# A change to a kernel

A Trainium2 kernel in raw Bass. Each change is traced through the code before it is run; then its result is given, and at the end why.

## The inputs

From the reference program:

~~~python
kernel_name = 'mk_gnn_ffn_d1_gnn_r8_68f33d'
~~~

The reference program's inputs, by name, type and shape:

~~~text
x: float32 [6250, 256]
src: int32 [106250]
dst: int32 [106250]
edge_weight: float32 [106250]
L0_gnn_W: float32 [256, 256]
L0_gnn_a1: float32 [256, 1]
L0_gnn_a2: float32 [256, 1]
L0_ffn_W_fx: float32 [256, 512]
L0_ffn_b_fx: float32 [512]
L0_ffn_W_x: float32 [256, 512]
L0_ffn_b_x: float32 [512]
L0_ffn_W_slice: float32 [64, 64]
L0_ffn_b_slice: float32 [64]
L0_ffn_W_q: float32 [64, 64]
L0_ffn_W_k: float32 [64, 64]
L0_ffn_W_v: float32 [64, 64]
L0_ffn_W_out: float32 [512, 256]
L0_ffn_b_out: float32 [256]
L0_ffn_temperature: float32 [1, 8, 1, 1]
~~~

## The kernel

This version passes the check below. Parts that the changes do not touch are left out, as marked.

~~~python
import numpy as np
from contextlib import ExitStack
import concourse.bass as bass
from concourse import mybir
F32 = mybir.dt.float32
BF16 = mybir.dt.bfloat16
I32 = mybir.dt.int32
U8 = mybir.dt.uint8
ALU = mybir.AluOpType
ACT = mybir.ActivationFunctionType
AX = mybir.AxisListType
P = 128
N = 6250
F = 256
E = 106250
NB = -(-N // P)
TAIL = N - (NB - 1) * P
# ... lines 18 to 24 stand in the diff
NT1 = NB * HEAD
TS = TL - 2 - HEAD
TQ = TS + 2
# ... lines 28 to 42 stand in the diff
FIRST = 7
GB = 8
STARTS = (G1 + 1, 12)
NPAIR = -(-NB // 2)
assert FIRST + G1 * PER >= NPAIR + 3
WG = 3
H = 8
G = 64
D = 64
HG = H * G
NP2 = H // 2
GW = F + 1
# ... lines 55 to 59 left out
ds = bass.ds
class Chain:
    def __init__(self, eng, sem):
        self.eng, self.sem, self.n, self.loop, self.per = eng, sem, 0, 0, 0
# ... lines 64 to 73 left out
def build(nc, x, src, dst, ew, W, a1, a2, W_fx, b_fx, W_x, b_x, W_slice, b_slice, W_q, W_k, W_v,
          W_out, b_out, temp, out, gtab, srt, ovs):
    with ExitStack() as ctx:
        def sb(name, shape, dt=F32):
            return ctx.enter_context(nc.sbuf_tensor(name, shape, dt))
        def sem(name):
            return ctx.enter_context(nc.semaphore(name))
        bank = [ctx.enter_context(nc.psum_tensor(f"bank{i}", [P, 512], F32)) for i in range(8)]
        res = sb("res", [P, NB, F])
        big = sb("big", [P, 4 * NB * P])
# ... lines 84 to 88 left out
        rows_t = sb("rows", [P, RW])
        rows = rows_t[:, 0:SL * GW].rearrange("p (u w) -> p u w", w=GW)
        S_t = sb("S", [P, SW])
        S = S_t[:, 0:(SL + 1) * P].rearrange("p (u r) -> p u r", r=P)
        class Carve:
            def __init__(self, t, at, end):
                self.t, self.at, self.end = t, at, end
            def __call__(self, n, dt=F32):
                v = self.t[:, self.at:self.at + n]
                self.at += n
                assert self.at <= self.end
                return v if dt == F32 else v.bitcast(dt)
        carve = Carve(big, NB * GW, 4 * NB * P)
        rowi = carve(EC, I32)
        coli = carve(EC, I32)
        packew = carve(2 * EC)
        packf, ewf = packew[:, 0:EC], packew[:, EC:2 * EC]
        hif = carve(EC)
        hib = carve(EC // 2, BF16)
        rankf = carve(EC)
        slotf = carve(EC)
        scan = carve(EC)
        sloti = carve(EC, I32)
        tmpi = carve(EC, I32)
        zeros = carve(LL // P)
        cnt, ntf, ctf, base = carve(NB), carve(NB), carve(NB), carve(NB)
        nti = carve(NB, I32)
        first = carve(NB)
        limit = carve(NB)
# ... lines 118 to 123 stand in the diff
        lower = carve(P)
        carve = Carve(rows_t, 2056 + 1024, RW)
        bxc3 = carve(3 * NP2).rearrange("p (c i) -> p c i", i=3)
        lg = sb("lg", [P, 2, HG])
        carve = Carve(lg[:, :, :].rearrange("p k n -> p (k n)"), 0, 2 * HG)
        lowerb = carve(P // 2, BF16)
        identb = carve(P // 2, BF16)
        iotab = carve(P // 2, BF16)
        iota1 = carve(P)
        ring1 = carve(NT1, I32)
# ... lines 134 to 153 stand in the diff
        firstd = carve(1)
# ... lines 155 to 167 stand in the diff
        ge = carve(OV)
        orec = carve(2)
        oreci = carve(1, I32)
        oidx = carve(1, I32)
        olo = carve(2, I32)
        olof = carve(1)
        orow = carve(GW)
        oS = carve(P)
        carve = Carve(S_t, 0, SW)
# ... lines 177 to 182 stand in the diff
        Wfx = carve(2 * HG).rearrange("p (k n) -> p k n", k=2)
        Wo = carve(NP2 * F).rearrange("p (c f) -> p c f", f=F)
        Pm = carve(NP2 * F).rearrange("p (c f) -> p c f", f=F)
        bfx = carve(HG)[0:1, :]
        nbT = carve(HG)[0:1, :]
        bob = carve(F)[0:G, :]
        W3 = carve(3 * P).rearrange("p (i n) -> p i n", n=P)
        carve = Carve(S_t, 0, SW)
        stg = carve(2 * HG).rearrange("p (k n) -> p k n", k=2)
        ot = carve(2 * F).rearrange("p (k f) -> p k f", k=2)
        iota = sb("iota", [P, P])
        iotap = sb("iotap", [P, 1])
        ident = sb("ident", [P, P])
# ... lines 196 to 209 left out
        novi = sb("novi", [1, 1], I32)
        slowi = sb("slowi", [1, 1], I32)
        neededi = sb("neededi", [1, 4, NB], I32)
# ... lines 213 to 218 stand in the diff
        bc = sb("bc", [P, 11])
# ... lines 220 to 259 left out
        s_zdma = sem("s_zdma")
# ... lines 261 to 271 left out
        s_ctc = sem("s_ctc")
# ... lines 273 to 279 stand in the diff
        s_tot = sem("s_tot")
        s_idx0 = sem("s_idx0")
        s_g1 = sem("s_g1")
# ... lines 283 to 288 stand in the diff
        s_out = sem("s_out")
# ... lines 290 to 302 left out
        s_orec = sem("s_orec")
# ... lines 304 to 325 left out
        s_gd = [sem(f"s_gd{k}") for k in range(GB)]
# ... lines 327 to 330 left out
        s_row = [sem(f"s_row{u}") for u in range(SL)]
# ... lines 332 to 340 left out
        s_seg = sem("s_seg")
# ... lines 342 to 381 left out
        LAST = NB - 1
        def turn(n):
            return n % SL
        def turns(n):
            return n // SL + 1
        def before(n):
# ... lines 388 to 393 stand in the diff
            return (b * TS + u) // RING + 1 + (NT1 + SL - 1 - slot(b, u)) // SL
        MARKS = (3, 7, TS, TQ - 1)
        def order(b, u):
            return NT1 + b * len(MARKS) + sum(u > m for m in MARKS)
        def done(b, u):
            return order(b, u) + 1
# ... lines 400 to 460 left out
        def _(sp):
            sp.wait_ge(s_clear, 1)
            for t, a in ((rowi, src), (coli, dst), (ewf, ew)):
                sp.dma_start(t[:, 0:ECOL], a[0:P * ECOL].rearrange("(p j) -> p j", p=P)).then_inc(s_edge, 16)
                sp.dma_start(t[0:EREST, ECOL:ECOL + 1],
                             a[P * ECOL:E].rearrange("(p j) -> p j", j=1)).then_inc(s_edge, 16)
# ... lines 467 to 474 stand in the diff
                sp.dma_start(res[:, lo:hi, :], x[lo * P:hi * P, :].rearrange("(b p) f -> p b f", p=P)).then_inc(s_x[k], 16)
            sp.dma_start(res[0:TAIL, LAST, :], x[LAST * P:N, :]).then_inc(s_x[1], 16)
            def store_g(b, k):
                sp.wait_ge(s_gt, b + 1)
                sp.dma_start(gtab[ds(b * P, P), :], Gt[:, k, :]).then_inc(s_gd[k], 16)
# ... lines 480 to 489 left out
            sp.wait_ge(s_run, 32 * G1)
# ... lines 491 to 498 left out
            with sp.If_ne(slow, 0):
                for k in range(len(KS) + 1):
                    sp.wait_ge(s_list[k], 32)
                for k in range(2):
                    sp.dma_start(srt[k * LL:(k + 1) * LL, :].rearrange("(p t) o -> p (t o)", p=P), zeros).then_inc(s_zdma, 16)
                for k in range(2):
                    sp.wait_ge(s_scat[k], 32 * EC // 2)
            def lists(lo, hi, sem):
                for k in range(2):
                    d = srec[:, k, NT1 + lo * TQ:NT1 + hi * TQ].rearrange("p (b t) -> p b t", t=TQ)
                    a = srt[k * LL + lo * PB:k * LL + hi * PB, :].rearrange("(b q) o -> b (q o)", q=PB)[:, HEAD * P:TL * P]
                    sp.dma_start(d[:, :, 0:TS], a[:, 0:TS * P].rearrange("b (p t) -> p b t", t=TS)).then_inc(sem, 16)
                    for u in range(TS, TQ):
# ... lines 512 to 517 stand in the diff
            with sp.If_ne(slow, 0):
                sp.wait_ge(s_nov, 1)
                nov = sp.value_load(novi[0:1, 0:1], min_val=1, max_val=OV)
# ... lines 521 to 527 stand in the diff
            sp.sem_inc(s_free, 1)
            def load_ov(b, k, start=False):
# ... lines 530 to 537 stand in the diff
                    lists(8 * CH, NB, s_srec[3])
            sp.wait_ge(s_ev, NB)
# ... lines 540 to 542 left out
            def store_o(b, k, n=P):
                sp.wait_ge(s_os, b + 1)
                sp.dma_start(out[ds(b * P, n), :], ot[0:n, k, :]).then_inc(s_od[k], 16)
# ... lines 546 to 552 left out
        def _(pool):
            pool.iota(iota[:, :], pattern=[[1, P]], base=0, channel_multiplier=0,
# ... lines 555 to 561 stand in the diff
            pool.memset(ones[:, :], 1.0).then_inc(s_const, 1)
            pool.memset(ones3[:, :], 1.0).then_inc(s_const, 1)
            def send(g, h):
                k = g % 2
                if g == 0 and h == 0:
                    pool.wait_ge(s_zdma, 32)
# ... lines 568 to 575 left out
            def fetch1(lo, hi):
                for n in range(lo, hi):
# ... lines 578 to 580 left out
                    if n % WG == 0 and n >= SL:
                        pool.wait_ge(s_seg, before(min(n + WG, NT1) - 1))
# ... lines 583 to 604 left out
            for k in range(GB):
                pool.wait_ge(s_gd[k], 16 * len(range(k, NB, GB)))
# ... lines 607 to 621 left out
            def scatter(i, k, start=False):
                for n, t in enumerate((packf, ewf)):
# ... lines 624 to 630 left out
                    pool.tensor_copy(ring_r[:, k, :], t[:, ds((i * 2 + k) * U, U)]).then_inc(s_stage, 1)
# ... lines 632 to 637 left out
            with pool.If_ne(slow, 0):
                pool.wait_ge(s_zdma, 64)
# ... lines 640 to 645 left out
            with pool.If_ne(slow, 0):
# ... lines 647 to 651 left out
                with pool.Fori(0, nov) as t:
                    pool.wait_ge(s_oidx, t + 1)
                    pool.sem_inc(s_tick, 1)
                    pool.indirect_dma_start(
                        orow, None, gtab[:, :], bass.IndirectOffsetOnAxis(ap=oidx, axis=0)).then_inc(s_orow, 16)
# ... lines 657 to 661 left out
            def gather(b):
# ... lines 663 to 669 left out
                for u in range(TS):
                    if freed(b, u) > seen[0]:
                        seen[0] = freed(b, u)
                        pool.wait_ge(s_seg, seen[0])
# ... lines 674 to 678 left out
                with pool.If_ne(more, 0):
                    pool.wait_ge(s_seg, freed(b, TS))
                    pool.sem_inc(s_tick, 1)
                    tile(TS, s_more)
                with pool.If_ne(most, 0):
                    pool.wait_ge(s_seg, freed(b, TS + 1))
                    pool.sem_inc(s_tick, 1)
                    tile(TS + 1, s_most)
            for b in range(NB):
                gather(b)
        @block.vector
# ... lines 690 to 696 stand in the diff
            v.memset(res[:, LAST, :], 0.0).then_inc(s_clear, 1)
# ... lines 698 to 705 left out
            step(v.tensor_copy(iotab, iota[:, :]))
            step(v.tensor_tensor(tri, iotab[:, 0:HC].unsqueeze(2).broadcast_to([P, HC, HC]),
                                 iotab[:, 0:HC].unsqueeze(1).broadcast_to([P, HC, HC]), ALU.is_gt))
            v.tensor_scalar(tri, tri, -1.0, None, ALU.mult)
# ... lines 710 to 717 stand in the diff
            step(v.tensor_copy(startb[0:VB, 0, :], firstd[0:VB, :].broadcast_to([VB, 2])))
# ... lines 719 to 746 stand in the diff
                for i, t in enumerate((packf, ewf)):
# ... lines 748 to 766 stand in the diff
                dve.wait_ge(s_quad, g + 1)
                step(v.tensor_reduce(at, quad_at(g).rearrange("p (q j) -> p j q", j=GC), AX.X, ALU.add))
                if g > G1 + 1:
                    v.tensor_copy(rankf[:, g * GC:(g + 1) * GC], rank2)
            def hot(g, h):
# ... lines 772 to 774 left out
                v.tensor_tensor(hot_s[h], r.unsqueeze(2).broadcast_to([P, HC, RUN]),
                                iota1[:, 0:RUN].unsqueeze(1).broadcast_to([P, HC, RUN]), ALU.is_equal).then_inc(s_hs, 1)
# ... lines 777 to 788 left out
            def gate(p):
# ... lines 790 to 795 left out
                v.scalar_tensor_tensor(sm[:, 0:n, q + 2:q + 3], sm[:, 0:n, q:q + 1], 1.0,
                                       std[:, bs[0]:bs[0] + n].unsqueeze(2), ALU.add, ALU.mult).then_inc(s_g1, 1)
                for b in bs:
                    if b >= GB:
                        dve.wait_ge(s_gd[b % GB], b // GB * 16)
# ... lines 801 to 815 left out
            lookup(0)
# ... lines 817 to 822 stand in the diff
            for h in range(2):
# ... lines 824 to 837 left out
            v.tensor_tensor(bxr.rearrange("p (h g) -> p h g", g=G),
                            bank[3][0:3, :].rearrange("p (h g) -> p h g", g=G),
                            bsr[:, :].unsqueeze(1).broadcast_to([3, H, G]), ALU.add).then_inc(s_wxd, 1)
            def bias():
# ... lines 842 to 849 left out
                v.scalar_tensor_tensor(P3[:, :], bxr, pick[:, 2:3], bxf, ALU.mult, ALU.add).then_inc(s_p3, 1)
# ... lines 851 to 892 left out
            def decode(r, low, ring, rows_, n):
# ... lines 894 to 896 left out
                v.tensor_scalar(ring, r, 7, None, ALU.logical_shift_right).then_inc(s_idx, 1)
# ... lines 898 to 901 left out
            def select1(ns):
                for n in ns:
                    if n >= SL:
                        dve.wait_ge(s_seg, before(n))
                    v.tensor_scalar(S[:, turn(n), :], iota[:, :], lof1[:, n:n + 1], srec[:, 1, n:n + 1],
                                    ALU.is_equal, ALU.mult).then_inc(s_S, 1)
            for g in range(1, NG):
                tiles = share(g, SLAG) if g >= G1 else [()] * 4
                if g == G1 + 1:
# ... lines 911 to 917 stand in the diff
                if g + 1 < NG:
# ... lines 919 to 957 left out
            v.tensor_scalar(part[0:NB, 4:5], bank[2][0:NB, 0:1], edge(TL - 2, NB), None, ALU.is_gt).then_inc(s_long, 1)
# ... lines 959 to 973 left out
            with dve.If_ne(slow, 0):
                gstep = Chain(dve, s_gen)
                dve.wait_ge(s_run, 32 * NG)
                dve.wait_ge(s_seg, NT1)
# ... lines 978 to 992 left out
                gstep(v.tensor_scalar(ntf[:, :], bank[0][:, 64:64 + NB], float(-TQ * P), 0.0, ALU.add, ALU.max))
                gstep(v.tensor_scalar(nti[:, :], ntf[:, :], float(P - 1), None, ALU.add))
                gstep(v.tensor_scalar(nti[:, :], nti[:, :], 7, None, ALU.logical_shift_right))
# ... lines 996 to 1002 stand in the diff
                v.tensor_scalar(novi[:, :], ctf[0:1, NB - 1:NB], 1.0, None, ALU.max).then_inc(s_nov, 1)
                dve.wait_ge(s_nov, 1)
                with dve.Fori(0, NB) as b:
                    gstep.enter(b, 0, 6)
# ... lines 1007 to 1014 left out
                v.tensor_copy(sloti, slotf).then_inc(s_slot, 1)
            with dve.If_ne(slow, 0):
# ... lines 1017 to 1023 left out
                v.tensor_scalar(ge[0:NB, :], iota_t[0:NB, :], ctcol[:, 0:1], None, ALU.is_ge).then_inc(s_ge, 1)
# ... lines 1025 to 1034 left out
                with dve.Fori(0, nov) as t:
                    dve.wait_ge(s_orec, t * 32 + 32)
                    v.tensor_copy(oreci, orec[:, 0:1]).then_inc(s_oS, 1)
                    dve.wait_ge(s_oS, t * 4 + 1)
                    v.tensor_scalar(oidx, oreci, 7, None, ALU.logical_shift_right).then_inc(s_oidx, 1)
                    v.tensor_scalar(olo[:, 0:1], oreci, P - 1, None, ALU.bitwise_and).then_inc(s_oS, 1)
# ... lines 1041 to 1043 left out
                    v.tensor_scalar(oS, iota[:, :], olof, orec[:, 1:2], ALU.is_equal, ALU.mult).then_inc(s_oS, 1)
                    off = dve.value_load(offi[0:1, ds(t, 1)], min_val=0, max_val=LAST * GW)
                    dve.wait_ge(s_oseg, t + 1)
                    v.tensor_tensor(accf[:, ds(off, GW)], accf[:, ds(off, GW)], bank[0][:, 0:GW], ALU.add).then_inc(s_oadd, 1)
# ... lines 1048 to 1055 left out
            def select(b, lo, hi):
                for u in range(lo, hi):
                    n = (b % CH) * TQ + u
                    if S_freed(b, u):
                        dve.wait_ge(s_seg, S_freed(b, u))
                    v.tensor_scalar(S[:, S_slot(b, u), :], iota[:, :], lof[:, b // CH % 2, n:n + 1],
                                    srec[:, 1, NT1 + b * TQ + u:NT1 + b * TQ + u + 1], ALU.is_equal, ALU.mult).then_inc(s_S, 1)
            def feat(b):
                return res[:, ds(b, 1), :].rearrange("p o f -> p (o f)")
            def take(b):
                k = b % 2
                dve.wait_ge(s_seg, done(b, TQ - 1))
                dve.wait_ge(s_ov[k], 16 * (b // 2 + 1))
                v.tensor_tensor(ag[:, :], bank[k][:, 0:GW], ovr[:, k, :], ALU.add).then_inc(s_ev, 1)
# ... lines 1070 to 1077 left out
            def shift(b):
                if b >= 2:
                    dve.wait_ge(*summed(b - 2))
                v.tensor_tensor(heads(lg[:, b % 2, :]), heads(bank[4][:, :]),
                                hm[:, 0, :].unsqueeze(2).broadcast_to([P, H, G]), ALU.subtract).then_inc(s_ls, 1)
            def weights(b):
# ... lines 1084 to 1087 left out
                v.tensor_tensor(w, w, hm[:, 2, :].unsqueeze(2).broadcast_to([P, H, G]), ALU.mult).then_inc(s_sw, 1)
            def gnn(b):
# ... lines 1090 to 1112 left out
                if b < LAST - 1:
                    select(b + 2, 0, 5)
                dve.wait_ge(s_rs0, b + 1)
                step(v.scalar_tensor_tensor(col(NW), col(VA), col(RS), col(RS), ALU.mult, ALU.mult))
# ... lines 1117 to 1126 stand in the diff
            for b in range(NB):
                take(b)
# ... lines 1129 to 1177 left out
            v.tensor_tensor(al[:, :, :], sc, nrm[:, 0, :].unsqueeze(2).broadcast_to([P, NP2, G]),
                            ALU.subtract).then_inc(s_mic, 1)
# ... lines 1180 to 1205 left out
        def _(act):
# ... lines 1207 to 1209 left out
            def guess(n, d, t, v):
                act.wait_ge(s_var, n)
                step(a.activation(t, v, ACT.Ln))
                a.activation(d, t, ACT.Exp, scale=-0.5).then_inc(s_rs0, 1)
            def front(g):
                k = g % 2
# ... lines 1216 to 1222 stand in the diff
                if g >= 2:
                    act.wait_ge(s_run, g * 32 - 32)
                a.copy(runs[k], run_bank(g)[0:VB, 0:2 * RUN]).then_inc(s_out, 1)
            def guess1(i):
# ... lines 1227 to 1229 left out
                a.activation(rstd[:, lo:hi], lnv[:, lo:hi], ACT.Exp, scale=-0.5).then_inc(s_q1, 1)
            def crossed1(p):
# ... lines 1232 to 1235 left out
                a.copy(xT1[:, p % 2, 0:w], bank[6][:, 0:w]).then_inc(s_pc, 1)
            def lift(p):
                for b in blocks(p):
                    act.wait_ge(s_gm, b + 1)
                    if b >= GB:
                        act.wait_ge(s_gd[b % GB], b // GB * 16)
                    a.copy(Gt[:, b % GB, :], bank[support_bank[b % 4]][:, 0:GW]).then_inc(s_gv, 1)
            def gate(p):
                for k, b in enumerate(blocks(p)):
# ... lines 1245 to 1248 left out
                    a.activation(sm[:, k, p % 4 * 4:p % 4 * 4 + 1], Gt[:, b % GB, F:GW], ACT.Exp,
                                 scale=nrs[:, b:b + 1]).then_inc(s_gx, 1)
# ... lines 1251 to 1256 left out
            def evac(ns):
                for n in ns:
                    i, u, last = tile_of(n)
                    if last:
                        k = i % 2
                        act.wait_ge(s_seg, n + 1)
                        if i >= 2:
                            act.wait_ge(s_pd[k], 16 * (i // 2))
                        a.copy(ovr[:, k, :], bank[6 + k][:, 0:GW]).then_inc(s_evac, 1)
# ... lines 1266 to 1273 left out
            for k in range(2):
                act.wait_ge(s_wxt, k + 1)
                a.copy(WxT[:, :, k * P:(k + 1) * P], bank[6 + k][:, :].rearrange("p (c n) -> p c n", n=P)).then_inc(s_wxc, 1)
# ... lines 1277 to 1302 left out
            def main(b):
# ... lines 1304 to 1308 left out
                    act.wait_ge(s_x1, b)
# ... lines 1310 to 1315 stand in the diff
                    expo(b - 2)
# ... lines 1317 to 1322 left out
                a.activation(xn[:, b % 3, :], res[:, b, :], ACT.Identity,
# ... lines 1324 to 1329 stand in the diff
                    act.wait_ge(*scored(b - 1))
                a.copy(xT[:, :], bank[6][:, 0:F]).then_inc(s_xc, 1)
# ... lines 1332 to 1334 left out
            def keep(b):
# ... lines 1336 to 1342 left out
                                     accum_out=nacc[:, c, b:b + 1])
# ... lines 1344 to 1349 stand in the diff
            crossed(LAST)
# ... lines 1351 to 1358 left out
            for c in range(2, NP2):
                m = a.activation(Mn[:, c, :], bank[3][:, (c % 2) * F:(c % 2 + 1) * F], ACT.Identity, bias=zcol[:, 0:1],
                                 scale=nrm[:, 1, c:c + 1])
            m.then_inc(s_ma, 1)
            act.wait_ge(s_mid, 1)
            a.copy(MnT[:, 1, :], bank[5][:, :]).then_inc(s_ma, 1)
# ... lines 1365 to 1368 left out
            a.copy(vd[G:P, :, G:P], v6[G:P, :, G:P]).then_inc(s_ma, 1)
            act.wait_ge(s_mic, 5)
            a.activation(al[:, :, :], al[:, :, :], ACT.Exp, scale=SCALE).then_inc(s_mia, 1)
            act.wait_ge(s_mid, 7)
            a.copy(Pm[:, 2:4, :], bank[7][:, :].rearrange("p (c f) -> p c f", f=F)).then_inc(s_ma, 1)
            def load(b, k, first):
                if not first:
                    act.wait_ge(s_o, b - 1)
                a.copy(stg[:, k, :].rearrange("p (c n) -> p c n", n=P), swt[:, :, ds(b * P, P)]).then_inc(s_wl, 1)
# ... lines 1378 to 1384 left out
        def _(pe):
            def mm(o, l, r, start=True, stop=True):
                return nc.tensor.matmul(o, l, r, start=start, stop=stop, skip_group_check=True)
            def above(g):
                k = g % 2
                pe.wait_ge(s_flag, g + 1)
# ... lines 1391 to 1397 stand in the diff
                if g:
# ... lines 1399 to 1407 stand in the diff
                    pe.wait_ge(s_hv, g * 2 + h + 1)
                    pe.wait_ge(s_hs, g * 2 + h + 1)
                for j in range(lo, hi):
                    m = mm(run_bank(g)[0:VB, h * RUN:(h + 1) * RUN], hot_v[h][:, j, :, :].rearrange("p v b -> p (v b)"),
# ... lines 1412 to 1417 left out
            def total(g):
                k = g % 2
                fresh = g == 0
                pe.wait_ge(s_bs, g + 1)
# ... lines 1422 to 1443 left out
            def support(p):
                pe.wait_ge(s_pc, p + 1)
                for k, b in enumerate(blocks(p)):
# ... lines 1447 to 1450 left out
                    mm(o, xT1[:, p % 2, k * F + P:(k + 1) * F], Wg[:, 1, :], False, True).then_inc(s_gm, 1)
# ... lines 1452 to 1458 left out
            def segment1(ns):
                for n in ns:
# ... lines 1461 to 1469 left out
                    mm(bank[6 + i % 2][:, 0:GW], S[:, turn(n), :], rows[:, turn(n), :], u == 0 and i < NB, last).then_inc(s_seg, 1)
# ... lines 1471 to 1523 left out
            nc.tensor.transpose(bank[0][0:1, 2 * P:3 * P], part[:, 0:1], ident[:, :]).then_inc(s_longt, 1)
# ... lines 1525 to 1527 left out
            with pe.If_ne(slow, 0):
                pe.wait_ge(s_cnt, 1)
                mm(bank[0][:, 0:NB], lower, cnt[:, :])
                mm(bank[0][:, 64:64 + NB], ones[:, :], cnt[:, :]).then_inc(s_pre, 1)
                pe.wait_ge(s_nov, 1)
                nov = pe.value_load(novi[0:1, 0:1], min_val=1, max_val=OV)
                mm(bank[0][0:NB, 128:129], ctf[0:1, :], ones[0:1, 0:1]).then_inc(s_ctc, 1)
# ... lines 1535 to 1540 left out
                with pe.Fori(0, nov) as t:
# ... lines 1542 to 1544 left out
                    mm(bank[0][:, 0:GW], oS, orow).then_inc(s_oseg, 1)
# ... lines 1546 to 1553 left out
            def segment(b, lo, hi):
                for u in range(lo, hi):
                    if u < TS:
                        pe.wait_ge(s_row[slot(b, u)], 16 * filled(b, u))
                    elif u == TS:
                        pe.wait_ge(s_more, pe.value_load(neededi[0:1, 1, b:b + 1], min_val=16, max_val=16 * NB))
                    else:
                        pe.wait_ge(s_most, pe.value_load(neededi[0:1, 3, b:b + 1], min_val=16, max_val=16 * NB))
                    pe.wait_ge(s_S, SEEN[b, u])
                    if u == 0 and b >= 2:
                        pe.wait_ge(s_ev, b - 1)
                    m = mm(bank[b % 2][:, 0:GW], S[:, S_slot(b, u), :], rows[:, slot(b, u), :], u == 0, u == TQ - 1)
                    if u in MARKS:
                        m.then_inc(s_seg, 1)
# ... lines 1568 to 1585 left out
            def turn_weights(b):
# ... lines 1587 to 1590 left out
                for c in range(NP2):
                    nc.tensor.transpose(bank[7][:, c * P:(c + 1) * P], w[:, c * P:(c + 1) * P], ident[:, :])
            def sums(b, lo=0, hi=NP2):
                w = lg[:, b % 2, :]
                for c in range(lo, hi):
# ... lines 1596 to 1602 stand in the diff
                    turn_weights(b - 3)
                segment(b + 1, 1, 2)
# ... lines 1605 to 1609 left out
                if b:
                    cross(b - 1)
# ... lines 1612 to 1618 stand in the diff
            logits(LAST - 1)
            turn_weights(LAST - 2)
# ... lines 1621 to 1701 left out
def kernel(**inputs):
# ... lines 1703 to 1713 left out
    gtab = nc.dram_tensor("gated_rows_dram", (NB * P, GW), F32, kind="Internal").ap()
    srt = nc.dram_tensor("sorted_edges_dram", (2 * LL, 1), F32, kind="Internal").ap()
# ... lines 1716 to 1719 left out
~~~

## The check

Each version is built for the chip and then run in the instruction-level simulator with its race detector on. The run must end, and the outputs must be finite and agree with the reference within bounds. A version can fail by a data race, a semaphore race, a deadlock, NaN or inf, wrong values, a read of memory that it has not written, or a refusal by the build. The simulator fills memory that was never written with NaN and refuses most reads of bytes that still belong to an earlier tile.

## Change 1, to the kernel above

~~~diff
--- before.py
+++ after.py
@@ -18,7 +18,9 @@
 ECOL = E // P
 EREST = E - ECOL * P
 EC = -(-(ECOL + 1) // 32) * 32
-TL = 19
+TL = 18
+NS = 3
+NX = NB + NS
 KS = (2, 4)
 KA = KS[0]
 HEAD = sum(KS)
@@ -28,15 +30,16 @@
 T = NT1 + NB * TQ
 OV = -(-(E // P + NB) // 2) * 2
 PB = TL * P + P
-LL = NB * PB + OV * P + (EC - ECOL) * P
+OB = NX * PB
+LL = OB + OV * P + (EC - ECOL) * P
 SL = 18
-RING = SL - 1
+RING = SL - 2
 CH = 4
 GC = 32
 HC = GC // 2
 RUN = 80
 NG = EC // GC
-VB = 2 * NB
+VB = 2 * NX
 GS = (4, 10)
 G1 = GS[0]
 PER = 6
@@ -118,6 +121,9 @@
         jump = carve(NB)
         st6 = carve(6 * NB).rearrange("p (b s) -> p b s", s=6)
         var, lnv, rstd, std, nrs, nwt = carve(NB), carve(NB), carve(NB), carve(NB), carve(NB), carve(NB)
+        bxr = scan[0:3, 0:HG]
+        bxh = carve(HG // 2, BF16)[0:3, :]
+        bxm = carve(HG // 2, BF16)[0:3, :]
         carve = Carve(rows_t, 0, RW)
         mask = carve(EC // 4, U8)
         onesb = carve(EC // 2, BF16)
@@ -134,20 +140,20 @@
         lof1 = carve(NT1)
         carve = Carve(big, 0, NB * GW)
         hot_s = [carve(HC * RUN).rearrange("p (j s) -> p j s", s=RUN) for k in range(2)]
-        hot_v = [carve(HC * VB).rearrange("p (j v b) -> p j v b", v=2, b=NB) for k in range(2)]
+        hot_v = [carve(HC * VB).rearrange("p (j v b) -> p j v b", v=2, b=NX) for k in range(2)]
         def halved(t, j):
             return t.rearrange("p (b h j) -> p b h j", h=2, j=j)
-        flags4 = halved(carve(NB * HC, BF16), HC)
-        flagsj = [carve(NB * HC, BF16).rearrange("p (h j b) -> p h j b", h=2, b=NB) for k in range(2)]
-        folded = [carve(NB * HC // 2, BF16).rearrange("p (h j b) -> p h j b", h=2, b=NB) for k in range(2)]
-        base2 = [carve(2 * NB, BF16).rearrange("p (h v b) -> p h v b", h=2, b=NB) for k in range(2)]
+        flags4 = halved(carve(NX * HC, BF16), HC)
+        flagsj = [carve(NX * HC, BF16).rearrange("p (h j b) -> p h j b", h=2, b=NX) for k in range(2)]
+        folded = [carve(NX * HC // 2, BF16).rearrange("p (h j b) -> p h j b", h=2, b=NX) for k in range(2)]
+        base2 = [carve(2 * NX, BF16).rearrange("p (h v b) -> p h v b", h=2, b=NX) for k in range(2)]
         same = carve(HC * GC // 2, BF16).rearrange("p (i h j) -> p i h j", h=2, j=HC)
         tri = carve(HC * HC // 2, BF16).rearrange("p (i j) -> p i j", j=HC)
         tri2 = bank[3][:, 0:HC * HC].rearrange("p (i j) -> p i j", j=HC)
-        iota2 = bank[4][:, 3 * GC:3 * GC + NB]
+        iota2 = bank[4][:, 3 * GC:3 * GC + NX]
         vals2 = bank[4][:, 0:2 * GC].rearrange("p (v j) -> p v j", j=GC)
         rank2 = bank[4][:, 2 * GC:3 * GC]
-        prod = carve((NB + HC) * HC, BF16)
+        prod = carve((NX + HC) * HC, BF16)
         runs = [carve(2 * RUN)[0:VB, :] for k in range(2)]
         neededf = carve(NB)[0:1, :]
         sumf = carve(NB)[0:1, :]
@@ -155,13 +161,18 @@
         over = carve(1)
         lastb = carve(1, BF16)
         lack = carve(2)
+        lane = carve(1)
         startb = carve(2, BF16).rearrange("p (i n) -> p i n", n=2)
         startr = carve(1)
         bound = carve(len(KS) + 4)
-        bxr = carve(HG)[0:3, :]
-        bxh = carve(HG // 2, BF16)[0:3, :]
-        bxm = carve(HG // 2, BF16)[0:3, :]
-        bxf = carve(HG)[0:3, :]
+        ST = NS * TL
+        carve = Carve(big, NB * GW, 4 * NB * P)
+        ownl = carve(EC)[:, 0:2 * ST].rearrange("p (k t) -> p k t", k=2)
+        ownr = carve(ST, I32)
+        owni = carve(2 * ST, I32).rearrange("p (k t) -> p k t", k=2)
+        ownf = carve(2 * ST).rearrange("p (k t) -> p k t", k=2)
+        ownhi = carve(ST * NB).rearrange("p (t b) -> p t b", b=NB)
+        ownlo = carve(ST * P).rearrange("p (t r) -> p t r", r=P)
         carve = Carve(rows_t, 0, RW)
         offi = carve(OV, I32)
         iota_t = carve(OV)
@@ -177,6 +188,7 @@
         Wg = carve(2 * GW).rearrange("p (k w) -> p k w", k=2)
         a2b = carve(F)
         xT1 = carve(4 * F).rearrange("p (q f) -> p q f", q=2)
+        bxf = carve(HG)[0:3, :]
         carve = Carve(rows_t, 0, 2056)
         Gt = carve(GB * GW).rearrange("p (k w) -> p k w", k=GB)
         carve = Carve(rows_t, 0, RW)
@@ -213,6 +225,7 @@
         idx = sb("idx", [VB, 2, 2], I32)
         ctcol = sb("ctcol", [NB, 1])
         part = sb("part", [P, Q])
+        ownw = sb("ownw", [P, NB])
         sm = sb("sm", [P, 2, 16])
         hm = sb("hm", [P, 3, H])
         RI, ZD, ZA, EX, LG, LD, VA, LV, RS, NW, NM = range(11)
@@ -273,7 +286,6 @@
         s_slot = sem("s_slot")
         s_stage = sem("s_stage")
         s_scat = [sem(f"s_scat{k}") for k in range(2)]
-        s_pack = sem("s_pack")
         s_flag = sem("s_flag")
         s_base = sem("s_base")
         s_bs = sem("s_bs")
@@ -283,6 +295,12 @@
         s_gr = sem("s_gr")
         s_prod = sem("s_prod")
         s_quad = sem("s_quad")
+        s_ownl = sem("s_ownl")
+        s_ownh = sem("s_ownh")
+        s_owns = sem("s_owns")
+        s_ownw = sem("s_ownw")
+        s_ownS = sem("s_ownS")
+        s_ownr = sem("s_ownr")
         s_hs = sem("s_hs")
         s_hv = sem("s_hv")
         s_put = sem("s_put")
@@ -388,6 +406,7 @@
             return n - SL + 1
         def slot(b, u):
             return (b * TS + u) % RING if u < TS else SL - 1
+        OWN = SL - 2
         def S_slot(b, u):
             return slot(b, u) if u <= TS else SL
         def filled(b, u):
@@ -467,8 +486,8 @@
             sp.wait_ge(s_clear, 3)
             sp.wait_ge(s_zero, 1)
             for k in range(2):
-                sp.dma_start(srt[k * LL:k * LL + NB * PB, :].rearrange("(p t) o -> p (t o)", p=P),
-                             zeros[:, 0:NB * PB // P]).then_inc(s_zdma, 16)
+                sp.dma_start(srt[k * LL:k * LL + OB, :].rearrange("(p t) o -> p (t o)", p=P),
+                             zeros[:, 0:OB // P]).then_inc(s_zdma, 16)
             for d, s in wloads:
                 sp.dma_start(d, s).then_inc(s_w, 16)
             for k, (lo, hi) in enumerate(((0, parts[0][1]), (parts[0][1], LAST))):
@@ -512,6 +531,10 @@
                         sp.dma_start(d[:, :, u:u + 1], a[:, u * P:(u + 1) * P].rearrange("b (p t) -> p b t", t=1),
                                      allow_slow_non_contiguous=True).then_inc(sem, 16)
             lists(0, CH, s_srec[0])
+            for k in range(2):
+                a = srt[k * LL + NB * PB:k * LL + OB, :].rearrange("(b q) o -> b (q o)", q=PB)[:, 0:TL * P]
+                sp.dma_start(ownl[:, k, :].rearrange("p (b t) -> p b t", t=TL),
+                             a.rearrange("b (p t) -> p b t", t=TL)).then_inc(s_ownl, 16)
             lists(CH, 4 * CH, s_srec[1])
             for k in range(2):
                 sp.wait_ge(s_pd[k], 16 * len(range(k, len(KS) * NB, 2)))
@@ -521,7 +544,7 @@
                 with sp.Fori(0, nov) as t:
                     sp.wait_ge(s_oadd, t + 1)
                     for k in range(2):
-                        sp.dma_start(orec[:, k:k + 1], srt[ds(t * P + (k * LL + NB * PB), P), :]).then_inc(s_orec, 16)
+                        sp.dma_start(orec[:, k:k + 1], srt[ds(t * P + (k * LL + OB), P), :]).then_inc(s_orec, 16)
                 sp.wait_ge(s_ovd, 1)
                 sp.dma_start(ovs.rearrange("p b w -> p (b w)"), accf).then_inc(s_ovs, 16)
                 sp.wait_ge(s_ovs, 16)
@@ -530,8 +553,14 @@
                 if not start:
                     sp.wait_ge(s_ev, b - 1)
                 sp.dma_start(ovr[:, k, :], ovs[:, b, :]).then_inc(s_ov[k], 16)
+            def load_own(b):
+                sp.wait_ge(s_seg, done(b - 1, TS) if b else NT1)
+                sp.dma_start(rows[:, OWN, :], gtab[b * P:(b + 1) * P, :]).then_inc(s_ownr, 16)
+            for k in range(GB):
+                sp.wait_ge(s_gd[k], 16 * len(range(k, NB, GB)))
             for b in range(NB):
                 load_ov(b, b % 2, b < 2)
+                load_own(b)
                 if b == CH:
                     lists(4 * CH, 8 * CH, s_srec[2])
                 if b == 5 * CH:
@@ -555,7 +584,7 @@
                       allow_small_or_imprecise_dtypes=True).then_inc(s_const, 1)
             pool.iota(iotap[:, :], pattern=[[1, 1]], base=0, channel_multiplier=1,
                       allow_small_or_imprecise_dtypes=True).then_inc(s_const, 1)
-            pool.iota(slotf[:, ECOL:EC], pattern=[[P, EC - ECOL]], base=NB * PB + OV * P, channel_multiplier=1,
+            pool.iota(slotf[:, ECOL:EC], pattern=[[P, EC - ECOL]], base=OB + OV * P, channel_multiplier=1,
                       allow_small_or_imprecise_dtypes=True).then_inc(s_const, 1)
             pool.iota(firstd[0:VB, :], pattern=[[1, 1]], base=0, channel_multiplier=PB,
                       allow_small_or_imprecise_dtypes=True).then_inc(s_const, 1)
@@ -690,7 +719,7 @@
         def _(dve):
             step = Chain(dve, s_dve)
             v = nc.vector
-            v.memset(rowi[:, ECOL:EC], NB * P)
+            v.memset(rowi[:, ECOL:EC], P * P // 2)
             v.memset(coli[:, ECOL:EC], 0)
             v.memset(ewf[:, ECOL:EC], 0.0).then_inc(s_clear, 1)
             v.memset(zeros, 0.0).then_inc(s_clear, 1)
@@ -710,8 +739,8 @@
             v.tensor_scalar(iota1, iota[:, :], 1.0, None, ALU.add)
             for i in range(3):
                 v.tensor_scalar(pick[:, i:i + 1], iotap[0:3, :], float(i), None, ALU.is_equal)
-            step(v.tensor_scalar(over[0:VB, :], iotap[0:VB, :], float(NB), None, ALU.is_ge))
-            step(v.scalar_tensor_tensor(firstd[0:VB, :], over[0:VB, :], float(LL - NB * PB), firstd[0:VB, :], ALU.mult, ALU.add))
+            step(v.tensor_scalar(over[0:VB, :], iotap[0:VB, :], float(NX), None, ALU.is_ge))
+            step(v.scalar_tensor_tensor(firstd[0:VB, :], over[0:VB, :], float(LL - OB), firstd[0:VB, :], ALU.mult, ALU.add))
             v.tensor_copy(idx[:, 0, 0:1], firstd[0:VB, :]).then_inc(s_idx0, 1)
             for i, c in enumerate(STEPS):
                 v.tensor_scalar(bound[0:VB, i:i + 1], firstd[0:VB, :], float(c * P), None, ALU.add)
@@ -719,28 +748,35 @@
             step(v.tensor_tensor(startr[0:VB, :], firstd[0:VB, :], startb[0:VB, 0, 0:1], ALU.subtract))
             step(v.tensor_copy(startb[0:VB, 1, :], startr[0:VB, :].broadcast_to([VB, 2])))
             v.tensor_scalar(padf[:, :], iotap[:, :], float(TAIL), None, ALU.is_ge)
+            step(v.tensor_scalar(lane, iotap[:, :], float(P // NS), float(NB), ALU.is_ge, ALU.add))
+            step(v.scalar_tensor_tensor(lane, iotap[:, :], float(2 * P // NS), lane, ALU.is_ge, ALU.add))
             dve.wait_ge(s_edge, 96)
-            step(v.tensor_scalar(sloti, rowi, 7, None, ALU.logical_shift_right))
-            step(v.tensor_scalar(tmpi, rowi, P - 1, None, ALU.bitwise_and))
-            step(v.tensor_copy(hif, sloti))
-            step(v.tensor_copy(hib, sloti))
-            step(v.scalar_tensor_tensor(tmpi, coli, 7, tmpi, ALU.logical_shift_left, ALU.bitwise_or))
-            v.tensor_copy(packf, tmpi).then_inc(s_pack, 1)
+            def unpack(lo, hi):
+                r, c, t, n = rowi[:, lo:hi], coli[:, lo:hi], tmpi[:, lo:hi], scan[:, lo:hi]
+                step(v.tensor_scalar(sloti[:, lo:hi], r, 7, None, ALU.logical_shift_right))
+                step(v.tensor_copy(hif[:, lo:hi], sloti[:, lo:hi]))
+                step(v.tensor_tensor(n, r, c, ALU.is_equal))
+                step(v.scalar_tensor_tensor(n, hif[:, lo:hi], lane, n, ALU.subtract, ALU.mult))
+                v.tensor_tensor(hib[:, lo:hi], hif[:, lo:hi], n, ALU.subtract)
+                step(v.tensor_scalar(t, r, P - 1, None, ALU.bitwise_and))
+                step(v.scalar_tensor_tensor(t, c, 7, t, ALU.logical_shift_left, ALU.bitwise_or))
+                step(v.tensor_copy(packf[:, lo:hi], t))
+            unpack(0, 2 * GC)
             def numbers(g):
-                return iota2 if g > G1 + 2 else iotab[:, 0:NB]
+                return iota2 if g > G1 + 2 else iotab[:, 0:NX]
             def flag(g):
                 k = g % 2
                 if g >= 2:
                     dve.wait_ge(s_base, g - 1)
                 step(v.tensor_tensor(flagsj[k], hib[:, g * GC:(g + 1) * GC].rearrange("p (h j) -> p h j", h=2).unsqueeze(3)
-                                     .broadcast_to([P, 2, HC, NB]),
-                                     numbers(g).unsqueeze(1).unsqueeze(1).broadcast_to([P, 2, HC, NB]), ALU.is_equal))
+                                     .broadcast_to([P, 2, HC, NX]),
+                                     numbers(g).unsqueeze(1).unsqueeze(1).broadcast_to([P, 2, HC, NX]), ALU.is_equal))
                 v.tensor_tensor(folded[k], flagsj[k][:, :, 0:HC // 2, :], flagsj[k][:, :, HC // 2:HC, :],
                                 ALU.add).then_inc(s_flag, 1)
             def mark(g):
                 step(v.tensor_tensor(flags4, hib[:, g * GC:(g + 1) * GC].rearrange("p (h j) -> p h j", h=2).unsqueeze(1)
-                                     .broadcast_to([P, NB, 2, HC]),
-                                     numbers(g).unsqueeze(2).unsqueeze(3).broadcast_to([P, NB, 2, HC]), ALU.is_equal))
+                                     .broadcast_to([P, NX, 2, HC]),
+                                     numbers(g).unsqueeze(2).unsqueeze(3).broadcast_to([P, NX, 2, HC]), ALU.is_equal))
             def values(g, h):
                 if g:
                     dve.wait_ge(s_put, g * 2 + h - 1)
@@ -748,19 +784,19 @@
                     w = vals2[:, i, h * HC:(h + 1) * HC] if g > G1 + 1 else t[:, g * GC + h * HC:g * GC + (h + 1) * HC]
                     m = v.tensor_tensor(hot_v[h][:, :, i, :],
                                         flagsj[g % 2][:, h, :, :],
-                                        w.unsqueeze(2).broadcast_to([P, HC, NB]), ALU.mult)
+                                        w.unsqueeze(2).broadcast_to([P, HC, NX]), ALU.mult)
                 m.then_inc(s_hv, 1)
             def later(g):
                 hb = hib[:, g * GC:(g + 1) * GC].rearrange("p (h j) -> p h j", h=2)
                 t = tri2 if g > G1 + 1 else tri
                 step(v.tensor_tensor(same, hb.unsqueeze(1).broadcast_to([P, HC, 2, HC]),
                                      hb.rearrange("p h i -> p i h").unsqueeze(3).broadcast_to([P, HC, 2, HC]), ALU.is_equal))
-                v.tensor_tensor(prod[:, NB * GC:(NB + HC) * GC].rearrange("p (i h j) -> p i h j", h=2, j=HC), same,
+                v.tensor_tensor(prod[:, NX * GC:(NX + HC) * GC].rearrange("p (i h j) -> p i h j", h=2, j=HC), same,
                                 t.unsqueeze(2).broadcast_to([P, HC, 2, HC]), ALU.mult)
             def lookup(g):
                 dve.wait_ge(s_bs, g + 1)
-                v.tensor_tensor(halved(prod[:, 0:NB * GC], HC), flags4,
-                                bank[0][:, 0:4 * NB].rearrange("p (h v b) -> p h v b", h=2, v=2)[:, :, 0, :].rearrange("p h b -> p b h").unsqueeze(3).broadcast_to([P, NB, 2, HC]),
+                v.tensor_tensor(halved(prod[:, 0:NX * GC], HC), flags4,
+                                bank[0][:, 0:4 * NX].rearrange("p (h v b) -> p h v b", h=2, v=2)[:, :, 0, :].rearrange("p h b -> p b h").unsqueeze(3).broadcast_to([P, NX, 2, HC]),
                                 ALU.mult).then_inc(s_prod, 1)
             def quad(g):
                 at = rank2 if g > G1 + 1 else rankf[:, g * GC:(g + 1) * GC]
@@ -817,6 +853,7 @@
             centre()
             for h in range(2):
                 values(0, h)
+            unpack(2 * GC, EC)
             quad(0)
             later(1)
             mark(1)
@@ -911,7 +948,7 @@
                     for k in range(GB):
                         dve.wait_ge(s_gd[k], 16 * len(range(k, NB, GB)))
                     decode1(0, CH * KA, 0)
-                    v.tensor_copy(iota2, iota[:, 0:NB])
+                    v.tensor_copy(iota2, iota[:, 0:NX])
                     step(v.tensor_copy(tri2, tri))
                 lookup(g)
                 pair(g, 0)
@@ -996,7 +1033,7 @@
                 gstep(v.tensor_copy(ntf[:, :], nti[:, :]))
                 gstep(v.tensor_tensor_scan(ctf[:, :], ones[:, 0:NB], ntf[:, :], 0.0, ALU.mult, ALU.add))
                 gstep(v.tensor_tensor(jump[:, :], ctf[:, :], ntf[:, :], ALU.subtract))
-                gstep(v.tensor_scalar(jump[:, :], jump[:, :], float(P), float(NB * PB), ALU.mult, ALU.add))
+                gstep(v.tensor_scalar(jump[:, :], jump[:, :], float(P), float(OB), ALU.mult, ALU.add))
                 gstep(v.tensor_tensor(jump[:, :], jump[:, :], limit[:, :], ALU.subtract))
                 gstep(v.tensor_tensor(base[:, :], first[:, :], bank[0][:, 0:NB], ALU.add))
                 gstep(v.tensor_scalar(base[:, :], base[:, :], -1.0, None, ALU.add))
@@ -1117,10 +1154,29 @@
                 step(v.tensor_scalar(col(NW), col(NW), -0.5, 1.5, ALU.mult, ALU.add))
                 step(v.tensor_tensor(col(RS), col(RS), col(NW), ALU.mult))
                 v.scalar_tensor_tensor(col(NM), bmv[:, 0:1], -1.0, col(RS), ALU.mult, ALU.mult).then_inc(s_rs, 1)
+            def own_codes():
+                dve.wait_ge(s_ownl, 32)
+                step(v.tensor_copy(ownr, ownl[:, 0, :]))
+                step(v.tensor_scalar(owni[:, 0, :], ownr, P - 1, None, ALU.bitwise_and))
+                step(v.tensor_scalar(owni[:, 1, :], ownr, 14, None, ALU.logical_shift_right))
+                step(v.tensor_copy(ownf, owni))
+            def own_flags(i):
+                ts = slice(i * TL, (i + 1) * TL)
+                step(v.tensor_tensor(ownhi[:, ts, :], iota[:, 0:NB].unsqueeze(1).broadcast_to([P, TL, NB]),
+                                     ownf[:, 1, ts].unsqueeze(2).broadcast_to([P, TL, NB]), ALU.is_equal))
+                v.tensor_tensor(ownhi[:, ts, :], ownhi[:, ts, :],
+                                ownl[:, 1, ts].unsqueeze(2).broadcast_to([P, TL, NB]), ALU.mult)
+                v.tensor_tensor(ownlo[:, ts, :], iota[:, :].unsqueeze(1).broadcast_to([P, TL, P]),
+                                ownf[:, 0, ts].unsqueeze(2).broadcast_to([P, TL, P]), ALU.is_equal).then_inc(s_ownh, 1)
             dve.wait_ge(s_srec[0], 96)
             decode2(0)
             select(0, 0, TQ)
-            select(1, 0, 5)
+            own_codes()
+            own_flags(0)
+            select(1, 0, 3)
+            own_flags(1)
+            select(1, 3, 5)
+            own_flags(2)
             dve.wait_ge(s_srec[1], 96)
             decode2(1)
             select(1, 5, 9)
@@ -1216,7 +1272,7 @@
                 act.wait_ge(s_base, g + 1)
                 if g >= 2:
                     act.wait_ge(s_tot, g)
-                a.copy(base2[k].rearrange("p h v b -> p (h v b)"), bank[0][:, 0:4 * NB]).then_inc(s_bs, 1)
+                a.copy(base2[k].rearrange("p h v b -> p (h v b)"), bank[0][:, 0:4 * NX]).then_inc(s_bs, 1)
             def runs_out(g):
                 k = g % 2
                 act.wait_ge(s_put, g * 2 + 2)
@@ -1310,6 +1366,8 @@
                 a.activation(pos[:, :], ag[:, 0:F], ACT.Relu, scale=col(RI)).then_inc(s_rel, 1)
                 act.wait_ge(s_l2, b + 1)
                 a.activation(neg[:, :], neg[:, :], ACT.Exp, scale=col(LD)).then_inc(s_ex, 1)
+                if b < LAST:
+                    own(b + 1)
                 if b:
                     crossed(b - 1)
                 if b >= 2:
@@ -1324,6 +1382,10 @@
                              bias=col(NM), scale=col(RS)).then_inc(s_xn, 1)
                 if b >= 3:
                     keep(b - 3)
+            def own(b):
+                if b:
+                    act.wait_ge(s_seg, done(b - 1, TS))
+                a.activation(S[:, OWN, :], ident[:, :], ACT.Copy, scale=ownw[:, b:b + 1]).then_inc(s_ownS, 1)
             def crossed(b):
                 act.wait_ge(*turned_over(b))
                 if b:
@@ -1344,6 +1406,11 @@
                 m.then_inc(s_wc, 1)
             act.wait_ge(s_free, 1)
             act.wait_ge(s_ovd, 1)
+            act.wait_ge(s_owns, 1)
+            a.copy(ownw[:, :], bank[5][:, 0:NB]).then_inc(s_ownw, 1)
+            act.wait_ge(s_ownw, 1)
+            act.wait_ge(s_seg, NT1)
+            own(0)
             for b in range(NB):
                 main(b)
             expo(LAST - 1)
@@ -1391,7 +1458,7 @@
                 if g:
                     pe.wait_ge(s_prod, g)
                 for j in range(HC // 2):
-                    m = mm(bank[0][:, 0:4 * NB], lowerb, folded[k][:, :, j, :].unsqueeze(2).broadcast_to([P, 2, 2, NB]), j == 0, j == HC // 2 - 1)
+                    m = mm(bank[0][:, 0:4 * NX], lowerb, folded[k][:, :, j, :].unsqueeze(2).broadcast_to([P, 2, 2, NX]), j == 0, j == HC // 2 - 1)
                 m.then_inc(s_base, 1)
             def quads(g):
                 pe.wait_ge(s_prod, g + 1)
@@ -1399,9 +1466,9 @@
                     pe.wait_ge(s_out, g if g <= G1 else g - 1)
                 o = quad_at(g)
                 wide = o.shape[-1]
-                for n in range(0, (NB + HC) * GC, wide):
-                    w = min(wide, (NB + HC) * GC - n)
-                    m = mm(o[:, 0:w], identb, prod[:, n:n + w], n == 0, n + wide >= (NB + HC) * GC)
+                for n in range(0, (NX + HC) * GC, wide):
+                    w = min(wide, (NX + HC) * GC - n)
+                    m = mm(o[:, 0:w], identb, prod[:, n:n + w], n == 0, n + wide >= (NX + HC) * GC)
                 m.then_inc(s_quad, 1)
             def put(g, h, lo=0, hi=HC):
                 if lo == 0:
@@ -1596,7 +1663,24 @@
                     m = mm(bank[2 + c // 2][:, (c % 2) * F:(c % 2 + 1) * F], w[:, c * P:(c + 1) * P], xn[:, b % 3, :], False, False)
                 if hi == NP2 and b + 4 > LAST:
                     m.then_inc(s_M, 1)
-            segment(0, 0, TQ)
+            def own_sums(i):
+                pe.wait_ge(s_ownh, i + 1)
+                for t in range(i * TL, (i + 1) * TL):
+                    m = mm(bank[5][:, 0:NB], ownlo[:, t, :], ownhi[:, t, :], t == 0, t == ST - 1)
+                if i == NS - 1:
+                    m.then_inc(s_owns, 1)
+            def own(b):
+                pe.wait_ge(s_ownr, 16 * (b + 1))
+                pe.wait_ge(s_ownS, b + 1)
+                mm(bank[b % 2][:, 0:GW], S[:, OWN, :], rows[:, OWN, :], False, False)
+            segment(0, 0, 6)
+            own_sums(0)
+            segment(0, 6, 9)
+            own_sums(1)
+            segment(0, 9, TQ - 1)
+            own_sums(2)
+            own(0)
+            segment(0, TQ - 1, TQ)
             for b in range(LAST):
                 segment(b + 1, 0, 1)
                 if b >= 3:
@@ -1612,7 +1696,9 @@
                 segment(b + 1, 3, 7)
                 if b:
                     logits(b - 1)
-                segment(b + 1, 7, TQ)
+                segment(b + 1, 7, 8)
+                own(b + 1)
+                segment(b + 1, 8, TQ)
             turn_weights(LAST - 3)
             sums(LAST - 3)
             cross(LAST - 1)
~~~

### Trace

Step 1. Hunks in order.
- TL 19 to 18; NS=3, NX=52.
- OB=NX*PB, LL regrown, RING=SL-2=16, VB=104.
- bxr moves onto `scan`; bxh and bxm join the tail of `big`; bxf moves to S_t.
- hot_v, flags, folded, base2, iota2, prod are widened to NX; `lane` and the own* carves in `big` are new.
- `ownw` is added; s_pack is removed; six s_own* semaphores are added.
- OWN=SL-2=16 becomes a reserved slot in rows and S.
- SP: zeroing up to OB, the ownl loads, the overflow base at OB, load_own.
- Pool: the slotf pad base.
- DVE: pad row 8192, firstd, lane, unpack, NX widths, jump base, own_codes, own_flags.
- ACT: base2 copy width, own(b), the ownw copy.
- PE: NX widths, own_sums into bank 5, own(b), a new split of the segments.

Step 2. Constants. NB=49, HEAD=6, NT1=294, TS=18-2-6=10, TQ=12. PB=19*128=2432 and OB=126464, so OB/P=988. OV=880 and LL/P=988+880+2=1870. VB=104 fits 128 partitions. MARKS=(3,7,10,11), still four distinct values.

Step 3. Space in `big`. The lower half: 2560+3328+832+1664+832+208+256+128+1088+320 words is 11216, plus about 120 small ones, under 12593. The upper half has 12495 words: 8736 for edge arrays, 1870 zeros, 392, 294, 294, then 512 for bxh and bxm, giving 12098. The own carves need 832+54+108+108+2646+6912=10660. All fit. bxf ends at word 2306 of S_t, within 19*128=2432.

Step 4. Does the pad still miss every flag? 8192>>7=64, outside 0..51, and the pad column 0 differs from 8192, so it is not taken for a self edge. Lanes are 49, 50 and 51, split at partitions 42 and 85. hib = hif-(hif-lane)*eq gives the lane for self edges and the block otherwise, exact in bf16. packf peaks near 800000, below 2^24.

Step 5. unpack(0,64) covers groups 0 and 1. The second unpack stands before quad(0), and each read of a previous result follows a `step`. unpack's scan accesses precede the printed bxr write on the same engine, and `step` waits that follow cover them, so that overlay holds in the printed lines. The call of bias() is left out, so bxf against select1 in S slots 14 to 17 cannot be judged. Uses of s_pack in omitted lines cannot be judged either.

Step 6. firstd: p=52 gives OB+(LL-OB)=LL, the start of the second array. Values are multiples of 128 up to 2*LL=478720; the first bf16 rounding leaves at most 1024 in multiples of 128, exact in the second. The split is sound.

Step 7. Own weights. pack&127 is the low row; pack>>14 is col>>7, equal to the row block for a self edge. ownlo as stationary and ownhi as moving operand give [128,49] in bank 5, with start at t==0 and stop at t==53. ACT scales ident by ownw[:, b], a diagonal matrix, and rows[OWN] holds block b of gtab. The arithmetic is right. A lane takes 2304 edges; whether the self edges spread over the partitions depends on inputs that are not printed.

Step 8. Overlay of swt on the own carves: ACT writes swt only after `act.wait_ge(s_owns, 1)`, and PE increments s_owns on its last own matmul. That closes it on the printed lines.

Step 9. Slot OWN in rows. Writer: `sp.wait_ge(s_seg, done(b - 1, TS) if b else NT1)`, then the DMA into rows[:, OWN, :] with `then_inc(s_ownr, 16)`. Reader: PE own(b), after `pe.wait_ge(s_ownr, 16 * (b + 1))`. The question is whether done(b-1,TS) implies that own(b-1) has run.
For a middle block such as b-1=5, PE runs segment(5,7,8), own(5), segment(5,8,12). Mark u=10 follows own(5), so matmul completion order makes the wait sufficient.
The last trip, b=48, waits on the mark of block 47, again after own(47). These trips close.

Step 10. First trip. order(0,10)=294+0+2=296 and done(0,10)=297. s_seg is 294 after phase 1, 295 after u=3, 296 after u=7, 297 after u=10. PE runs segment(0,0,6), own_sums(0), segment(0,6,9), own_sums(1), then `segment(0, 9, TQ - 1)`, which is u=9 and u=10. The increment to 297 is attached to u=10. Only then come own_sums(2) and own(0). So load_own(1) is released before own(0) has read rows[:, OWN, :].

Step 11. Does anything else hold SP? After load_own(0), SP does load_ov(1, 1, True), whose `if not start` skips the wait. Next is load_own(1), with only s_seg>=297. The GB gd waits stand before the loop. Nothing waits on s_ownr or s_ownS. PE reached u=10 without looking at s_ownr, since its first such wait is in own(0). Therefore load_own(1) is unordered with the PE read of block 0. It is also unordered with load_own(0), which writes the same slot and whose completion nobody has awaited. The Trainium skill's DMA page says that two DMAs on the same engine or queue are not ordered; only the completion semaphore orders them.

Step 12. Likelihood on real timing. own_sums(2) waits for s_ownh>=3, behind own_flags(2) on DVE, with 2304 elements for ownlo alone, then runs 18 matmuls. The second load has ample time to be issued and to land first; block 0 would then use the rows of block 1. The missing order exists on every schedule. A secondary fault is that increments of both loads can meet the wait s_ownr>=16.

Step 13. The S side. ACT own(1) also waits on 297, but sits in main(0) after s_l2>=1. take(0), which needs done(0,TQ-1)=298 and so follows own(0), presumably feeds it; the s_l2 producer is in omitted lines. The diagonal seems covered, while the rows slot is not.

Step 14. Weighing. The certain fault is the unordered second DMA write to rows[:, OWN, :], against both the first load and PE's own(0). It involves the same bytes from the moment load_own(1) issues, ahead of any output comparison. The semaphore ambiguity on s_ownr comes from the same gap and ranks second. Wrong values would come later still. The forecast is a data race at block 0 of the main loop.

Verdict before the run: it fails with a data race (chance of passing: 5 in 100).

### Result

The version failed with a data race.

~~~text
RaceCondition: Single-core race (core 0)
WRITE(rows) without proper synchronization with prior op WRITE(rows) that updates s_ownr to 16, but this WRITE only waited on s_ownr >= 0. Both are SDMA packets (numbered per (queue, engine) ring, over the whole run, in the order their producers registered them): prior is packets on HWDGE queue of SP (qSPDynamicHW) engines 0,1,2,3,4,5,6,7,8,9,10,11,12,13,14,15 (#95 on engine 0); current is packets on HWDGE queue of SP (qSPDynamicHW) engines 0,1,2,3,4,5,6,7,8,9,10,11,12,13,14,15 (#97 on engine 0): same ring (engine 0), but no packet from #95 up to (not including) #97 carries DMB or WB, and a bi [cut]
Prior Instruction I-267 :  SP DMACopy wait:S[s_seg]>=294 out=[dt.float32@rows_set+4112:[[4736, 128], [1, 257]]] in=[dt.float32@gated_rows_dram_set:[[257, 128], [1, 257]]] queue=qSPDynamicHW mode=Copy oob_is_err=True cce_op=AluOpType.bypass single_packet=False ant_dge_precooked=True  update:S[s_ownr]+=16
Current Instruction I-270 :  SP DMACopy wait:S[s_seg]>=297 out=[dt.float32@rows_set+4112:[[4736, 128], [1, 257]]] in=[dt.float32@gated_rows_dram_set+32896:[[257, 128], [1, 257]]] queue=qSPDynamicHW mode=Copy oob_is_err=True cce_op=AluOpType.bypass single_packet=False ant_dge_precooked=True  update:S[s_ownr]+=16
~~~

## Trying a fix

Steps 10 and 11 found it: I-267 is load_own(0), waiting for 294, and I-270 is load_own(1), released at 297 by mark u=10 before own(0) awaits s_ownr. Moving own(0) before u=TS gives that mark its meaning for SP and ACT alike.

~~~diff
--- before.py
+++ after.py
@@ -1678,8 +1678,8 @@
             segment(0, 6, 9)
             own_sums(1)
-            segment(0, 9, TQ - 1)
+            segment(0, 9, TS)
             own_sums(2)
             own(0)
-            segment(0, TQ - 1, TQ)
+            segment(0, TS, TQ)
             for b in range(LAST):
                 segment(b + 1, 0, 1)
~~~

Count 297 now follows own(0), which has waited for s_ownr>=16, so both the second load and ACT's rewrite of S[:, OWN, :] are ordered; no count changes. own(0) needs only DVE's flags, ACT's copy and the first load, none of which appears to wait for 297. What remains is a fault that the early stop hid: left-out waits in the main loop, late overlays of rows, or a lane overflowing. Chance of passing: 80 in 100.

The patched version passed the check.

The run confirms the first try's cause: with `own(0)` ahead of u=10, the check passes (the patched version was not run on a chip). The patch cures the fault. It gives up an overlap: block 0's u=10 matmul now stands behind `own_sums(2)`. By the printed lines, making both refills await u=11 would also do. ACT's copy stands in its turn behind `act.wait_ge(s_free, 1)` and `act.wait_ge(s_ovd, 1)`. The patched run ended, so neither of these needs count 297.

## Why change 1 failed

A progress mark frees a slot only if the slot's reader comes before it and the load is known complete, here through that reader's wait for the load's full completion count. The second condition rests on the Trainium skill's DMA page: queue order does not order two writes, and only the full completion count shows that the data has landed. Before the change slot 16 belonged to the ring, with a semaphore of its own in `s_row`, and Pool's refills waited for `freed(b, u)`. A chip is open to the same harm.

The trace in hindsight. Steps 10 and 11 decided it, and their counts hold. The second fault named, increments of both loads meeting one wait, has the same cause and is gone in the patched version: the second load's increments are now ordered after that wait. The pass also settles, for the check and its inputs, the doubts about the bxf overlay and the removed s_pack, and shows no harm from the spread of self edges over partitions; all of these doubts rested on left-out lines or unseen inputs. Step 13's cover of ACT's `own(1)` was presumed from left-out lines; in the patched version the mark that it waits for follows `own(0)`. Step 12's timing was a guess, not run.

To carry over. When a slot is refilled on a progress mark, check in the prologue as well as in the loop that the marked instruction comes after the slot's consumer. Also check that this consumer has waited for the previous load's completion semaphore.
